# A change to a kernel

A Trainium2 kernel in raw Bass. Each change is traced through the code before it is run; then its result is given, and at the end why.

## The inputs

The reference program's inputs, by name, type and shape:

~~~text
L0_attn_x: float32 [8, 256, 128]
L0_attn_ln1_g: float32 [128]
L0_attn_ln1_b: float32 [128]
L0_attn_ln2_g: float32 [128]
L0_attn_ln2_b: float32 [128]
L0_attn_rms_in_w: float32 [128]
L0_attn_Wq: float32 [128, 128]
L0_attn_Wk: float32 [128, 128]
L0_attn_Wv: float32 [128, 256]
L0_attn_conv_q_w: float32 [128, 4]
L0_attn_conv_k_w: float32 [128, 4]
L0_attn_conv_v_w: float32 [256, 4]
L0_attn_Wa: float32 [128, 4]
L0_attn_dt_bias: float32 [4]
L0_attn_A_log: float32 [4]
L0_attn_Wb: float32 [128, 4]
L0_attn_Wg: float32 [128, 256]
L0_attn_o_norm_w: float32 [64]
L0_attn_Wo: float32 [256, 128]
L0_attn_W2: float32 [128, 128]
L0_attn_b2: float32 [128]
L0_ffn_w_gate: float32 [352, 128]
L0_ffn_w_up: float32 [352, 128]
L0_ffn_w_down: float32 [128, 352]
~~~

## The kernel

This version passes the check below. Parts that the changes do not touch are left out, as marked.

~~~python
from contextlib import ExitStack
import concourse.bass as bass
from concourse import mybir
F32 = mybir.dt.float32
BF16 = mybir.dt.bfloat16
I32 = mybir.dt.int32
U16 = mybir.dt.uint16
ALU = mybir.AluOpType
ACT = mybir.ActivationFunctionType
AX_X = mybir.AxisListType.X
P = 128
NB, T, D = 8, 256, 128
H, KD, VD = 4, 32, 64
CONV = 4
C = 32
NC = T // C
TPB = T // P
NT = NB * TPB
NG = NB * NC
HV = H * VD
KEY = H * KD
FFN = 352
BLOCK = 16
LN_EPS = 1e-5
RMS_EPS = 1e-6
class Steps:
    def __init__(self, eng, sem, base, per):
        self.eng, self.sem, self.base, self.per, self.n = eng, sem, base, per, 0
    def did(self, ins):
        ins.then_inc(self.sem, 1)
        self.n += 1
    def wait(self):
        self.eng.wait_ge(self.sem, self.base + self.n)
    def end(self):
        assert self.n == self.per, (self.n, self.per)
def rsqrt(eng, st, y, x, t):
    st.did(eng.tensor_scalar(t.bitcast(I32), x.bitcast(I32), 1, None, ALU.logical_shift_right))
    st.wait()
    st.did(eng.tensor_scalar(y.bitcast(I32), t.bitcast(I32), -1.0, 1597463007.0, ALU.mult, ALU.add))
    for _ in range(3):
        st.wait()
        st.did(eng.tensor_tensor(t, y, y, ALU.mult))
        st.wait()
        st.did(eng.scalar_tensor_tensor(t, t, -0.5, x, ALU.mult, ALU.mult))
# ... lines 45 to 50 stand in the diff
            return ctx.enter_context(nc.sbuf_tensor(name, shape, dt))
        def ps(name, shape):
            return ctx.enter_context(nc.psum_tensor(name, shape, F32))
        def sem(name):
# ... lines 55 to 139 stand in the diff
            for k, name in enumerate(("ln2_g", "ln2_b")):
                sp.dma_start(keep["ln2"][:, k:k + 1], d[name].rearrange("(p a) -> p a", a=1)).then_inc(late_in, 16)
            sp.wait_ge(pads, 1)
            full = FFN // P
            for k, name in enumerate(("w_gate", "w_up")):
# ... lines 145 to 157 stand in the diff
            for stored in v_stored:
                sp.wait_ge(stored, 16 * NB // 2)
# ... lines 160 to 337 stand in the diff
            return ctx.enter_context(nc.sbuf_tensor(name, shape, dt))
        def ps(name, shape):
            return ctx.enter_context(nc.psum_tensor(name, shape, F32))
        def sem(name):
            return ctx.enter_context(nc.semaphore(name))
        kq, ident, qk_decay, v_sc, scal, lp, tail_c = (
            keep[k] for k in ("kq", "ident", "qk_decay", "v_sc", "scal", "lp", "tail_c"))
        raw = sb("raw", [NG, 2 * H, 2, C])
# ... lines 346 to 359 left out
        n2 = sb("n2", [NG, 2, H * C])
        r2n = sb("r2n", [NG, 2, H * C])
# ... lines 362 to 365 left out
        quant = sb("quant", [NG, 6, H * C])
# ... lines 367 to 382 left out
        own = sem("dve_steps2")
        act_done = sem("act_done2")
        xa_ready = sem("xa_ready")
# ... lines 386 to 403 left out
        half = NC // 2
        @block.sync
        def _(sp):
            sp.dma_start(raw[:, :, :, :].rearrange("g r k i -> g (r k) i"),
                         d["row_scratch"].rearrange("r k (g i) -> g (r k) i", i=C)).then_inc(raw_in, 16)
            sp.dma_start(bias4[:, :], d["dt_bias"].partition_broadcast(NG)).then_inc(raw_in, 16)
            sp.dma_start(alog4[:, :], d["A_log"].partition_broadcast(NG)).then_inc(raw_in, 16)
            for h in range(H):
                sp.dma_start(v_sc[h * C:(h + 1) * C, :, :],
                             d["v_scratch"].rearrange("(g i) (h v) -> h i g v", i=C, h=H)[h]).then_inc(v_in, 16)
            for u_ in range(2):
                sp.wait_ge(m_ready, half * (u_ + 1))
# ... lines 416 to 424 left out
        def _(pool):
# ... lines 426 to 436 left out
            pool.tensor_tensor(v_sc[:, :, :], v_sc[:, :, :],
                               v_scale[:, :].unsqueeze(2).to_broadcast([P, NG, VD]), ALU.mult).then_inc(v_scaled, 1)
        @block.scalar
        def _(act):
            act.wait_ge(raw_in, 48)
            act.activation(nega4[:, :], alog4[:, :], ACT.Exp).then_inc(eb_ready, 1)
            act.activation(eb[:, :, :], raw[:, H:, 0, :], ACT.Exp, scale=-1.0).then_inc(eb_ready, 1)
            act.wait_ge(xa_ready, 1)
            act.activation(u[:, :, :], ax[:, :, :], ACT.Exp, scale=-1.0).then_inc(act_done, 1)
            act.wait_ge(g_ready, 1)
            act.activation(quant[:, 0, :], xa[:, :, :].rearrange("g h i -> g (h i)"), ACT.Exp).then_inc(a_ready, 1)
# ... lines 448 to 462 left out
        def _(pe):
            mm = nc.tensor.matmul
# ... lines 465 to 469 left out
            for k in range(4):
                pe.wait_ge(ai_ready, k + 1)
                mm(ps_a[k][:, :], headone[:, :], ai[:, k * 16:(k + 1) * 16, :], start=True, stop=True).then_inc(a_mm, 1)
# ... lines 473 to 486 left out
        def _(v):
# ... lines 488 to 490 left out
            st.did(v.tensor_reduce(i32[:, :], ident_h, AX_X, ALU.add))
            st.wait()
            st.did(v.tensor_copy(i32z[:, :], i32[:, :]))
            st.did(v.tensor_copy(i32t[:, :].rearrange("p (g i) -> p g i", i=C), i32[:, :].unsqueeze(1).to_broadcast([P, 16, C])))
            st.wait()
            st.did(v.memset(i32z[:, 0:1], 0.0))
            v.wait_ge(raw_in, 48)
            st.did(v.tensor_tensor(xa[:, :, :], raw[:, 0:H, 0, :], bias4[:, :].unsqueeze(2).to_broadcast([NG, H, C]), ALU.add))
# ... lines 499 to 506 stand in the diff
            v.wait_ge(act_done, 1)
            st.did(v.tensor_scalar(den[:, :, :], u[:, :, :], 2.0, None, ALU.add))
            st.wait()
            st.did(v.reciprocal(rden[:, :, :], den[:, :, :]))
            st.wait()
# ... lines 512 to 516 left out
            src, dst = pa, pb
            for k in (15, 13, 11, 9, 7, 5, 3):
                st.wait()
                st.did(v.scalar_tensor_tensor(dst[:, :, :], src[:, :, :], 1.0 / k, s2[:, :, :], ALU.add, ALU.mult))
                src, dst = dst, src
            st.wait()
            st.did(v.scalar_tensor_tensor(dst[:, :, :], src[:, :, :], 1.0, s1[:, :, :], ALU.add, ALU.mult))
            st.did(v.tensor_scalar(ax[:, :, :], xa[:, :, :], 0.0, None, ALU.max))
            st.wait()
            st.did(v.scalar_tensor_tensor(src[:, :, :], dst[:, :, :], 2.0, ax[:, :, :], ALU.mult, ALU.add))
            v.wait_ge(eb_ready, 2)
            st.wait()
            v.scalar_tensor_tensor(xa[:, :, :], src[:, :, :], -1.0, nega4[:, :].unsqueeze(2).to_broadcast([NG, H, C]),
                                   ALU.mult, ALU.mult).then_inc(g_ready, 1)
            st.did(v.tensor_scalar(eb[:, :, :], eb[:, :, :], 1.0, None, ALU.add))
# ... lines 532 to 538 stand in the diff
            v.wait_ge(a_ready, 1)
            v.wait_ge(const, 3 + H)
            st.did(v.tensor_tensor(dec0[:, :], quant[:, 0, :], keep0[:, :], ALU.mult))
            st.wait()
            st.did(v.tensor_tensor(dec1[:, :], quant[:, 0, :], dec0[:, :], ALU.subtract))
            st.wait()
            st.did(v.tensor_tensor_scan(quant[:, 3, :], dec0[:, :], dec1[:, :], 0.0, ALU.mult, ALU.add))
            st.wait()
            v.tensor_copy(quant[:, 5, :].rearrange("g (h i) -> g h i", h=H),
                          quant[:, 3, C - 1::C].unsqueeze(2).to_broadcast([NG, H, C])).then_inc(quant_ready, 1)
# ... lines 549 to 553 left out
            for k in range(4):
                v.tensor_tensor(ai[:, k * 16:(k + 1) * 16, :], scal[:, 0, k * 16:(k + 1) * 16].unsqueeze(2).to_broadcast([P, 16, C]),
                                i32z[:, :].unsqueeze(1).to_broadcast([P, 16, C]), ALU.mult).then_inc(ai_ready, 1)
            for k in range(4):
                v.wait_ge(a_mm, k + 1)
                v.tensor_tensor_scan(decay[:, k * 16:(k + 1) * 16, :].rearrange("p g i -> p (g i)"), ps_a[k][:, :], i32t[:, :],
                                     0.0, ALU.mult, ALU.add).then_inc(decay_ready, 1)
# ... lines 561 to 565 left out
            def matrices(c, s):
                v.wait_ge(k_mm, c + 1)
                pk = ps_k[s][:, :].rearrange("p (b k i) -> p b k i", b=NB, k=2)
# ... lines 569 to 584 left out
def recur(nc, d, keep):
    with ExitStack() as ctx:
        def sb(name, shape, dt=F32):
            return ctx.enter_context(nc.sbuf_tensor(name, shape, dt))
        def ps(name, shape):
            return ctx.enter_context(nc.psum_tensor(name, shape, F32))
        def sem(name):
            return ctx.enter_context(nc.semaphore(name))
        kq, ident, qk_decay, v_sc, scal, lp, tail_c, o_sb = (
# ... lines 594 to 614 left out
        f3 = sb("f3", [P, NG])
        f4 = sb("f4", [P, NG])
# ... lines 617 to 633 left out
        w_ready = sem("w_ready")
# ... lines 635 to 641 left out
        own = sem("dve_steps3")
# ... lines 643 to 684 left out
        def _(act):
# ... lines 686 to 705 left out
            def square(c):
# ... lines 707 to 709 left out
                act.activation(osq[:, :, :], o_sb[:, :, bass.ds(c, 1), :].rearrange("p b c v -> p b (c v)"), ACT.Square).then_inc(osq_ready, 1)
# ... lines 711 to 725 left out
        def _(pe):
            mm = nc.tensor.matmul
            def turn(c, s):
# ... lines 729 to 734 left out
            def step(c, s, m, ahead):
                later = not isinstance(c, int) or c >= 2
                for half in range(2):
                    pe.wait_ge(state_ready, 2 * c + half + 1)
# ... lines 739 to 748 left out
                for half in range(2):
                    pe.wait_ge(r_ready, 2 * c + half + 1)
# ... lines 751 to 756 left out
                for half in range(2):
                    pe.wait_ge(w_ready, 2 * c + half + 1)
# ... lines 759 to 774 left out
        def _(v):
# ... lines 776 to 780 left out
            def step(c, s, last_sum):
                st = Steps(v, own, c * PER, PER)
                bc = lambda q, half: scal[:, q, bass.ds(c * NB + half * HB, HB)].unsqueeze(2).to_broadcast([P, HB, VD])
                for half in range(2):
                    v.wait_ge(ks_mm, 2 * c + half + 1)
                    st.did(v.tensor_tensor(halves(gks, half), ps_c[half][:, :, 0:VD], bc(3, half), ALU.mult))
                for half in range(2):
                    v.wait_ge(own, c * PER + half + 1)
                    vs = v_sc[:, :, :].rearrange("p (b c) v -> p b (c v)", b=NB)[:, half * HB:(half + 1) * HB, bass.ds(c * VD, VD)]
                    v.tensor_tensor(halves(r_sb, half), vs, halves(gks, half), ALU.subtract).then_inc(r_ready, 1)
                for half in range(2):
                    st.did(v.tensor_tensor(halves(faded, half), halves(state, half), bc(5, half), ALU.mult))
                for half in range(2):
                    v.wait_ge(z_mm, 2 * c + half + 1)
                    v.tensor_tensor(halves(wt_sb, half), ps_c[half][:, :, 0:VD],
                                    tail_c[:, bass.ds(c * NB + half * HB, HB)].unsqueeze(2).to_broadcast([P, HB, VD]), ALU.mult)
                    v.tensor_tensor(halves(w_sb, half), ps_c[half][:, :, 0:VD], bc(1, half), ALU.mult).then_inc(w_ready, 1)
                if last_sum:
                    last_sum()
                for half in range(2):
                    v.wait_ge(grow_mm, 2 * c + half + 1)
                    v.wait_ge(own, c * PER + 3 + half)
                    v.tensor_tensor(halves(state, half), halves(faded, half), ps_c[half][:, :, 0:VD], ALU.add).then_inc(state_ready, 1)
# ... lines 804 to 811 left out
            def sum_squares(c):
                v.wait_ge(osq_ready, c + 1)
                v.tensor_reduce(ss[:, bass.ds(c * NB, NB)], osq[:, :, :], AX_X, ALU.add).then_inc(summed, 1)
# ... lines 815 to 820 left out
            st = Steps(v, own, NC * PER, 0)
            v.wait_ge(summed, NC)
            st.did(v.tensor_tensor(f1[:, :], scal[:, 4, :], scal[:, 4, :], ALU.mult))
            st.wait()
            st.did(v.scalar_tensor_tensor(f2[:, :], f1[:, :], 1.0 / VD, ss[:, :], ALU.mult, ALU.mult))
            st.wait()
            st.did(v.tensor_scalar(f1[:, :], f2[:, :], RMS_EPS, None, ALU.add))
# ... lines 828 to 834 stand in the diff
                f = f4[:, :].rearrange("p (c b) -> p b c", c=NC)[:, 2 * g:2 * g + 2, :].unsqueeze(3).to_broadcast([P, 2, NC, VD])
                v.tensor_tensor(o_sb[:, 2 * g:2 * g + 2, :, :], o_sb[:, 2 * g:2 * g + 2, :, :], f, ALU.mult).then_inc(o_scaled, 1)
def layer_factors(v, st, mv, var, fac, shift, tmp):
    st.did(v.tensor_scalar(var[:, :], mv[:, :, 1], LN_EPS, None, ALU.add))
    st.wait()
    rsqrt(v, st, fac[:, :], var[:, :], tmp[:, :])
# ... lines 841 to 848 stand in the diff
            return ctx.enter_context(nc.sbuf_tensor(name, shape, dt))
        def ps(name, shape):
            return ctx.enter_context(nc.psum_tensor(name, shape, F32))
        def sem(name):
            return ctx.enter_context(nc.semaphore(name))
        x_sb, xn, gate, ident, wo, x1, fac, shift = (
            keep[k] for k in ("x", "xn", "gate", "ident", "wo", "x1", "fac", "shift"))
        on = sb("on", [P, 2, TPB, HV])
        og = sb("og", [P, 2, TPB, HV])
        ogT = [sb(f"ogT{i}", [P, TPB, 2, P]) for i in range(2)]
        stats = sb("stats4", [P, NT, 6])
        mv = sb("mv4", [P, NT, 2])
# ... lines 861 to 871 left out
        own = sem("dve_steps4")
        block = ctx.enter_context(nc.Block())
        @block.sync
        def _(sp):
            def load(n, s):
                if not isinstance(n, int) or n >= 2:
                    sp.wait_ge(gated, n - 1)
                sp.dma_start(on[:, s, :, :], d["o_scratch"][bass.ds(n * T, T), :].rearrange("(t p) f -> p t f", p=P)).then_inc(on_in[s], 16)
# ... lines 880 to 885 left out
        def _(pool):
            def weigh(n, s, m):
# ... lines 888 to 890 left out
                pool.tensor_tensor(og[:, s, :, :].rearrange("p t f -> p (t f)"), on[:, s, :, :].rearrange("p t f -> p (t f)"),
                                   gate[:, bass.ds(n * TPB * H, TPB * H), :].rearrange("p a v -> p (a v)"), ALU.mult).then_inc(gated, 1)
            def both(n):
                pool.wait_ge(x1_ready, n + 1)
                dst = x_sb[:, bass.ds(n * TPB, TPB), :]
                pool.tensor_tensor(dst, dst, x1[:, bass.ds(n * TPB, TPB), :], ALU.add).then_inc(x01_ready, 1)
# ... lines 897 to 906 left out
        def _(pe):
            def turn(n, s):
# ... lines 909 to 933 left out
        def _(act):
            def take(n, s):
# ... lines 936 to 938 left out
                act.activation(ogT[s][:, :, :, :], ps_og[s][:, :, :, :], ACT.Copy).then_inc(ogT_ready, 1)
# ... lines 940 to 945 left out
        def _(v):
            def residual(n, s):
# ... lines 948 to 951 left out
                for t in range(TPB):
                    v.bn_stats(stats[:, bass.ds(n * TPB + t, 1), :].rearrange("p a k -> p (a k)"), tile_of(x1, n * TPB + t)).then_inc(own, 1)
# ... lines 954 to 963 left out
def gelu_layer(nc, d, keep):
    with ExitStack() as ctx:
        def sb(name, shape, dt=F32):
            return ctx.enter_context(nc.sbuf_tensor(name, shape, dt))
        def ps(name, shape):
            return ctx.enter_context(nc.psum_tensor(name, shape, F32))
        def sem(name):
            return ctx.enter_context(nc.semaphore(name))
# ... lines 972 to 977 left out
        stats = sb("stats5", [P, NT, 6])
        mv = sb("mv5", [P, NT, 2])
# ... lines 980 to 990 left out
        own = sem("dve_steps5")
        block = ctx.enter_context(nc.Block())
        @block.scalar
        def _(act):
            def normalise(n, s):
                if not isinstance(n, int) or n >= 2:
                    act.wait_ge(h2_mm, n - 1)
                for t in range(TPB):
                    k = n * TPB + t
                    last = act.activation(h2[:, s, t, :], tile_of(x1, k), ACT.Identity,
                                          bias=shift[:, bass.ds(k, 1)], scale=fac[:, bass.ds(k, 1)])
                last.then_inc(h2_ready, 1)
            def affine(n, s):
# ... lines 1004 to 1006 left out
                act.activation(h2T[:, s, :], ps_h[s][:, :], ACT.Identity, bias=ln2[:, 1:2], scale=ln2[:, 0:1]).then_inc(h2T_ready, 1)
# ... lines 1008 to 1032 left out
        def _(pe):
            def turn(n, s):
# ... lines 1035 to 1057 left out
        def _(v):
            def bias(n, s):
# ... lines 1060 to 1090 left out
    st.did(v.tensor_reduce(amax, by(x), AX_X, ALU.max, apply_absolute_value=True))
# ... lines 1092 to 1107 left out
WCH = 3
def feed_forward(nc, d, keep):
    with ExitStack() as ctx:
        def sb(name, shape, dt=F32):
            return ctx.enter_context(nc.sbuf_tensor(name, shape, dt))
        def ps(name, shape):
            return ctx.enter_context(nc.psum_tensor(name, shape, F32))
        def sem(name):
            return ctx.enter_context(nc.semaphore(name))
        x2, ident, fac2, shift2, wf = (keep[k] for k in ("x2", "ident", "fac2", "shift2", "wf"))
# ... lines 1118 to 1149 left out
        hT = sb("hT6", [P, TPB, WCH, P])
# ... lines 1151 to 1156 left out
        own = sem("dve_steps6")
# ... lines 1158 to 1172 left out
        hT_ready = sem("hT_ready6")
# ... lines 1174 to 1216 left out
        def _(act):
            for j in range(2):
                act.wait_ge(wt_mm, j + 1)
                act.activation(wgu[:, j, :], (ps_g, ps_up)[j][0][:, 0:FFN], ACT.Copy).then_inc(wt_ready, 1)
            act.wait_ge(wt_mm, 3)
            act.activation(wdn[:, :, :].rearrange("p c f -> p (c f)"), ps_g[1][:, 0:WCH * P], ACT.Copy).then_inc(wt_ready, 1)
            def normalise(n, s):
                if not isinstance(n, int) or n >= 2:
                    act.wait_ge(y_steps, n * FP4_STEPS - FP4_STEPS)
                for t in range(TPB):
                    k = n * TPB + t
                    last = act.activation(y[:, s, t * D:(t + 1) * D], tile_of(x2, k), ACT.Identity,
                                          bias=shift2[:, bass.ds(k, 1)], scale=fac2[:, bass.ds(k, 1)])
                last.then_inc(y_ready, 1)
            def take_y(n, s):
# ... lines 1232 to 1234 left out
                act.activation(yT[:, s, :, :], ps_y[:, :, :], ACT.Copy).then_inc(yT_ready, 1)
            def silu(n):
                for t in range(TPB):
                    act.wait_ge(gu_mm, n * TPB + t + 1)
                    act.activation(sg[:, t, :], ps_g[t][:, 0:FFN], ACT.Silu).then_inc(sg_ready, 1)
            def take_h(n):
                for t in range(TPB):
                    act.wait_ge(h_mm, n * TPB + t + 1)
                    if not (isinstance(n, int) and n == 0):
                        act.wait_ge(dn_mm, n)
                    act.activation(hT[:, t, :, :], ps_hT[t][:, :, :], ACT.Copy).then_inc(hT_ready, 1)
# ... lines 1246 to 1263 left out
        def _(pe):
            mm = nc.tensor.matmul
            pe.wait_ge(wq_ready, 1)
            for j in range(3):
                dst = (ps_g[0], ps_up[0], ps_g[1])[j]
# ... lines 1269 to 1278 left out
            def gate_up(n, s):
                pe.wait_ge(yT_ready, n + 1)
                for t in range(TPB):
# ... lines 1282 to 1284 left out
                    mm(ps_up[t][:, 0:FFN], yT[:, s, t, :], wgu[:, 1, :], start=True, stop=True).then_inc(gu_mm, 1)
            def turn_h(n, s):
                for t in range(TPB):
                    pe.wait_ge(hq_ready, n * TPB + t + 1)
                    if not (isinstance(n, int) and n == 0):
                        pe.wait_ge(hT_ready, n * TPB + t - 1)
# ... lines 1291 to 1293 left out
            def down(n):
                if not (isinstance(n, int) and n == 0):
                    pe.wait_ge(out_ready, n)
                for t in range(TPB):
                    pe.wait_ge(hT_ready, n * TPB + t + 1)
# ... lines 1299 to 1329 left out
        def _(v):
# ... lines 1331 to 1334 left out
            v.tensor_tensor(w_q[:, :, :].rearrange("p c (g k) -> p (c g) k", k=BLOCK), w_r[:, :].rearrange("p (g k) -> p g k", k=BLOCK),
                            w_scale[:, :].unsqueeze(2).to_broadcast([P, WN // BLOCK, BLOCK]), ALU.mult).then_inc(wq_ready, 1)
# ... lines 1337 to 1361 left out
            def output(n, s, m):
# ... lines 1363 to 1365 left out
                v.tensor_tensor(out_sb[:, s, :, :], x2[:, bass.ds(n * TPB, TPB), :], ps_d[:, :, :], ALU.add).then_inc(out_ready, 1)
# ... lines 1367 to 1378 left out
                output(i * 2 + 1, 1, i)
            multiply(NB - 1)
            round_h(NB - 1, 1)
            output(NB - 2, 0, NB // 2 - 1)
            output(NB - 1, 1, NB // 2 - 1)
# ... lines 1384 to 1390 stand in the diff
    "W2": ("L0_attn_W2", None), "b2": ("L0_attn_b2", None), "w_gate": ("L0_ffn_w_gate", None),
    "w_up": ("L0_ffn_w_up", None), "w_down": ("L0_ffn_w_down", None),
}
def program(nc, d):
    with ExitStack() as ctx:
        def sb(name, shape, dt=F32):
            return ctx.enter_context(nc.sbuf_tensor(name, shape, dt))
        keep = {
            "x": sb("x_sb", [P, NT, D]),
            "xn": sb("xn", [P, NT, D]),
            "gate": sb("gate", [P, NT * H, VD]),
# ... lines 1402 to 1406 left out
            "wf": sb("wf", [P, 3 * WCH, P]),
# ... lines 1408 to 1449 left out
~~~

## The check

Each version is built for the chip and then run in the instruction-level simulator with its race detector on. The run must end, and the outputs must be finite and agree with the reference within bounds. A version can fail by a data race, a semaphore race, a deadlock, NaN or inf, wrong values, a read of memory that it has not written, or a refusal by the build. The simulator fills memory that was never written with NaN and refuses most reads of bytes that still belong to an earlier tile.

## Change 1, to the kernel above

~~~diff
--- before.py
+++ after.py
@@ -45,6 +45,24 @@
         st.wait()
         st.did(eng.scalar_tensor_tensor(y, t, 1.5, y, ALU.add, ALU.mult))
 RSQRT_STEPS = 11
+def tile_of(t, k):
+    return t[:, bass.ds(k, 1), :].rearrange("p a f -> p (a f)")
+def peeled(eng, first, second):
+    first(0, 0, 0)
+    first(1, 1, 0)
+    second(0, 0, 0)
+    first(2, 0, 1)
+    second(1, 1, 0)
+    with eng.Fori(0, NB // 2 - 2) as i:
+        first(i * 2 + 3, 1, i + 1)
+        second(i * 2 + 2, 0, i + 1)
+        first(i * 2 + 4, 0, i + 2)
+        second(i * 2 + 3, 1, i + 1)
+    first(NB - 1, 1, NB // 2 - 1)
+    second(NB - 2, 0, NB // 2 - 1)
+    second(NB - 1, 1, NB // 2 - 1)
+def after(n, k):
+    return not isinstance(n, int) or n >= k
 def project(nc, d, keep):
     with ExitStack() as ctx:
         def sb(name, shape, dt=F32):
@@ -55,85 +73,88 @@
             return ctx.enter_context(nc.semaphore(name))
         x_sb, xn, kq, gate = keep["x"], keep["xn"], keep["kq"], keep["gate"]
         ident, wf = keep["ident"], keep["wf"]
+        G = 2
+        GT = NT // G
         w_raw = sb("w_raw", [P, 2 * KEY + 2 * HV + 2 * H])
-        w_in = sb("w_in", [P, HV + 2 * H])
-        w_kqv = sb("w_kqv", [P, 2 * KEY + HV])
-        w_tap = sb("w_tap", [P, CONV, 2 * KEY + HV])
-        taps = sb("taps", [P, CONV, 2 * KEY + HV])
+        w_in = sb("w_in", [P, 2 * KEY + 2 * HV + 2 * H])
+        w_tap = sb("w_tap", [P, CONV, HV])
+        taps = sb("taps", [P, CONV, HV])
+        kq_taps = sb("kq_taps", [P, 2, CONV])
         rms_col = sb("rms_col", [P, 1])
         ln1 = sb("ln1", [P, 2, D])
         onw = sb("onw", [P, VD])
         headsum = sb("headsum", [P, 2, 2 * H])
-        stats = sb("stats", [P, 2, TPB, 6])
-        mv = sb("mv", [P, 2, TPB, 2])
-        v4 = sb("v4", [P, 2, 2 * TPB])
-        r4 = sb("r4", [P, 2, 2 * TPB])
-        m4 = sb("m4", [P, 2, 2 * TPB])
-        t4 = sb("t4", [P, 2, 2 * TPB])
-        ssq = sb("ssq", [P, 2, TPB])
-        v2 = sb("v2", [P, 2, TPB])
-        r2 = sb("r2", [P, 2, TPB])
-        t2 = sb("t2", [P, 2, TPB])
-        h0 = sb("h0", [P, 2, TPB, D])
-        h1 = sb("h1", [P, 2, TPB, D])
-        hsq = sb("hsq", [P, TPB, D])
+        stats = sb("stats", [P, NT, 6])
+        mv = sb("mv", [P, NT, 2])
+        v4 = sb("v4", [P, 2, NT])
+        r4 = sb("r4", [P, 2, NT])
+        m4 = sb("m4", [P, 2, NT])
+        t4 = sb("t4", [P, 2, NT])
+        ssq = sb("ssq", [P, NT])
+        v2 = sb("v2", [P, NT])
+        r2 = sb("r2", [P, NT])
+        t2 = sb("t2", [P, NT])
+        h0 = sb("h0", [P, NT, D])
+        h1 = sb("h1", [P, NT, D])
+        hsq = sb("hsq", [P, NT, D])
         hr = sb("hr", [P, 2, TPB, D])
         hT = sb("hT", [P, 2, CONV - 1 + T])
-        th_kq = sb("th_kq", [P, 2 * T])
-        th_vg = sb("th_vg", [P, 2, 2 * HV])
+        raw_kq = sb("raw_kq", [P, 2, 2, CONV - 1 + T])
+        acc = sb("acc", [P, 2, 2, T])
         sq = sb("sq", [P, 2, 2 * T])
-        v_out = sb("v_out", [P, 4, HV])
-        g_out = sb("g_out", [P, 2, HV])
+        vg_out = sb("vg_out", [P, 2 * TPB, H, 2, VD])
         rows = sb("rows", [2 * H, 2, NB * T])
         ps_T = [ps(f"ps_T{i}", [P, T]) for i in range(2)]
         ps_kq = [ps(f"ps_kq{i}", [P, 2 * T]) for i in range(2)]
-        ps_vg = [ps(f"ps_vg{i}", [P, 2 * HV]) for i in range(2)]
+        ps_vg = [ps(f"ps_vg{i}", [P, H, 2, VD]) for i in range(2)]
         ps_row = [ps(f"ps_row{i}", [2 * H, 2 * T]) for i in range(2)]
-        x_in = sem("x_in")
+        x_in = [sem(f"x_in{i}") for i in range(G)]
         w_loaded = sem("w_loaded")
+        t_loaded = sem("t_loaded")
+        rms_loaded = sem("rms_loaded")
+        ln1_loaded = sem("ln1_loaded")
         w_ready = sem("w_ready")
         const_ready = sem("const_ready")
+        pads = sem("pads")
+        late_in = sem("late_in")
         dve = sem("dve_steps")
         affine0 = sem("affine0")
-        xc_ready = sem("xc_ready")
+        h0_ready = sem("h0_ready")
         affine = sem("affine")
         sq_done = sem("sq_done")
         hr_ready = sem("hr_ready")
         hT_mm = sem("hT_mm")
         hT_ready = sem("hT_ready")
         kq_mm = sem("kq_mm")
+        raw_ready = sem("raw_ready")
+        conv = sem("conv_steps")
+        kq_ready = sem("kq_ready")
+        kqsq_ready = sem("kqsq_ready")
         vg_mm = sem("vg_mm")
-        th_ready = sem("th_ready")
-        thv_ready = sem("thv_ready")
-        kq_ready = sem("kq_ready")
         vg_ready = sem("vg_ready")
-        kqsq_ready = sem("kqsq_ready")
         row_mm = sem("row_mm")
         row_ready = sem("row_ready")
         gate_ready = sem("gate_ready")
-        v_stored = [sem(f"v_stored{i}") for i in range(4)]
+        v_stored = [sem(f"v_stored{i}") for i in range(2 * TPB)]
         row_stored = sem("row_stored")
-        pads = sem("pads")
-        late_in = sem("late_in")
-        SCAL_AT = 2 * TPB + 5 + RSQRT_STEPS
-        DVE_PER = SCAL_AT + 1 + RSQRT_STEPS
-        LOADS = 16 * (6 + 3 * 1 + 1 + 2 + 1)
+        FAC = 2 * GT + 4 + RSQRT_STEPS
+        RMS = 1 + RSQRT_STEPS
+        CSTEPS = 2 * (CONV - 1)
+        GB = GT // TPB
+        VAT = 2 * KEY
         block = ctx.enter_context(nc.Block())
-        def pipeline(eng, first, second):
-            first(0, 0, 0)
-            first(1, 1, 0)
-            second(0, 0, 0)
-            with eng.Fori(0, NB // 2 - 1) as i:
-                first(i * 2 + 2, 0, i + 1)
-                second(i * 2 + 1, 1, i)
-                first(i * 2 + 3, 1, i + 1)
-                second(i * 2 + 2, 0, i + 1)
-            second(NB - 1, 1, NB // 2 - 1)
         @block.sync
         def _(sp):
             xv = d["x"].rearrange("b (t p) f -> p (b t) f", p=P)
-            for i in range(4):
-                sp.dma_start(x_sb[:, i * NT // 4:(i + 1) * NT // 4, :], xv[:, i * NT // 4:(i + 1) * NT // 4, :]).then_inc(x_in, 16)
+            for g in range(G):
+                for half in range(2):
+                    k = (g * 2 + half) * GT // 2
+                    sp.dma_start(x_sb[:, k:k + GT // 2, :], xv[:, k:k + GT // 2, :]).then_inc(x_in[g], 16)
+            for k, name in enumerate(("ln1_g", "ln1_b")):
+                sp.dma_start(ln1[:, k, :], d[name].partition_broadcast(P)).then_inc(ln1_loaded, 16)
+            sp.dma_start(kq_taps[:, 0, :], d["ck"]).then_inc(t_loaded, 16)
+            sp.dma_start(kq_taps[:, 1, :], d["cq"]).then_inc(t_loaded, 16)
+            sp.dma_start(onw[:, :], d["o_norm_w"].partition_broadcast(P)).then_inc(t_loaded, 16)
             sp.dma_start(keep["wo"][:, :, :], d["Wo"].rearrange("(c p) f -> p c f", p=P)).then_inc(late_in, 16)
             sp.dma_start(keep["w2"][:, :], d["W2"]).then_inc(late_in, 16)
             sp.dma_start(keep["b2"][:, :], d["b2"].partition_broadcast(P)).then_inc(late_in, 16)
@@ -145,13 +166,14 @@
                 sp.dma_start(wf[:, k * WCH:k * WCH + full, :], d[name][0:full * P, :].rearrange("(c p) f -> p c f", p=P)).then_inc(late_in, 16)
                 sp.dma_start(wf[0:FFN - full * P, k * WCH + full, :], d[name][full * P:, :]).then_inc(late_in, 16)
             sp.dma_start(wf[:, 2 * WCH:, :].rearrange("p c k -> p (c k)")[:, 0:FFN], d["w_down"]).then_inc(late_in, 16)
-            def store_v(n, s, m):
-                for t in range(TPB):
-                    sp.wait_ge(vg_ready, n * TPB * 2 + 2 * t + 2)
-                    sp.dma_start(d["v_scratch"][bass.ds((n * TPB + t) * P, P), :], v_out[:, s * 2 + t, :]).then_inc(v_stored[s * 2 + t], 16)
+            def store_v(n, s):
+                for t in range(TPB):
+                    sp.wait_ge(vg_ready, n * TPB + t + 1)
+                    sp.dma_start(d["v_scratch"][bass.ds((n * TPB + t) * P, P), :].rearrange("p (h v) -> p h v", h=H),
+                                 vg_out[:, s * TPB + t, :, 0, :]).then_inc(v_stored[s * TPB + t], 16)
             with sp.Fori(0, NB // 2) as i:
-                store_v(i * 2, 0, i)
-                store_v(i * 2 + 1, 1, i)
+                store_v(i * 2, 0)
+                store_v(i * 2 + 1, 1)
             sp.wait_ge(row_ready, NB)
             sp.dma_start(d["row_scratch"], rows[:, :, :]).then_inc(row_stored, 16)
             sp.wait_ge(row_stored, 16)
@@ -160,178 +182,204 @@
             sp.wait_ge(late_in, 16 * 10)
         @block.gpsimd
         def _(pool):
-            pool.memset(wf[:, WCH - 1::WCH, :], 0.0).then_inc(pads, 1)
             own = Steps(pool, const_ready, 0, 0)
             own.did(pool.memset(ident[:, :], 0.0))
             own.did(pool.memset(hT[:, :, 0:CONV - 1], 0.0))
             own.did(pool.memset(headsum[:, :, :], 0.0))
+            own.did(pool.memset(raw_kq[:, :, :, 0:CONV - 1], 0.0))
             own.wait()
             own.did(pool.affine_select(out=ident[:, :], in_=ident[:, :], compare_op=ALU.not_equal, fill=1.0,
                                        base=0, pattern=[[-1, P]], channel_multiplier=1))
+            pool.memset(wf[:, WCH - 1::WCH, :], 0.0).then_inc(pads, 1)
             for h in range(H):
                 own.wait()
                 own.did(pool.memset(headsum[h * KD:(h + 1) * KD, 0, H + h:H + h + 1], 1.0))
                 own.wait()
                 own.did(pool.memset(headsum[h * KD:(h + 1) * KD, 1, h:h + 1], 1.0))
-            assert own.n == 4 + 2 * H
-            def weigh_gate(n, s, m):
-                for t in range(TPB):
-                    pool.wait_ge(vg_ready, n * TPB * 2 + 2 * t + 2)
-                    pool.tensor_tensor(gate[:, bass.ds((n * TPB + t) * H, H), :],
-                                       g_out[:, t, :].rearrange("p (h v) -> p h v", h=H),
+            assert own.n == 5 + 2 * H
+            own.wait()
+            pool.wait_ge(w_loaded, 16 * 6)
+            pool.wait_ge(rms_loaded, 16 * 2)
+            pool.tensor_scalar(w_in[:, :], w_raw[:, :], rms_col[:, 0:1], None, ALU.mult).then_inc(w_ready, 1)
+            pool.wait_ge(w_ready, 1)
+            for i in range(CONV):
+                pool.tensor_tensor(w_tap[:, i, :], w_in[:, VAT:VAT + HV], taps[:, i, :], ALU.mult).then_inc(w_ready, 1)
+            pool.wait_ge(t_loaded, 16 * 3)
+            def weigh_gate(n, s):
+                for t in range(TPB):
+                    pool.wait_ge(vg_ready, n * TPB + t + 1)
+                    pool.tensor_tensor(gate[:, bass.ds((n * TPB + t) * H, H), :], vg_out[:, s * TPB + t, :, 1, :],
                                        onw[:, :].unsqueeze(1).to_broadcast([P, H, VD]), ALU.mult).then_inc(gate_ready, 1)
             with pool.Fori(0, NB // 2) as i:
-                weigh_gate(i * 2, 0, i)
-                weigh_gate(i * 2 + 1, 1, i)
+                weigh_gate(i * 2, 0)
+                weigh_gate(i * 2 + 1, 1)
         @block.scalar
         def _(act):
             c = 0
             for name, w in (("Wk", KEY), ("Wq", KEY), ("Wv", HV), ("Wg", HV), ("Wa", H), ("Wb", H)):
                 act.dma_start(w_raw[:, c:c + w], d[name]).then_inc(w_loaded, 16)
                 c += w
-            c = 0
-            for name, w in (("ck", KEY), ("cq", KEY), ("cv", HV)):
-                act.dma_start(taps[:, :, c:c + w], d[name].partition_broadcast(P)).then_inc(w_loaded, 16)
-                c += w
-            act.dma_start(rms_col[:, :], d["rms_w"].rearrange("(p a) -> p a", a=1)).then_inc(w_loaded, 16)
-            act.dma_start(ln1[:, 0, :], d["ln1_g"].partition_broadcast(P)).then_inc(w_loaded, 16)
-            act.dma_start(ln1[:, 1, :], d["ln1_b"].partition_broadcast(P)).then_inc(w_loaded, 16)
-            act.dma_start(onw[:, :], d["o_norm_w"].partition_broadcast(P)).then_inc(w_loaded, 16)
-            def norms(n, s, m):
-                act.wait_ge(dve, n * DVE_PER + SCAL_AT)
-                for t in range(TPB):
-                    tile = x_sb[:, bass.ds(n * TPB + t, 1), :].rearrange("p a f -> p (a f)")
-                    act.activation(xn[:, bass.ds(n * TPB + t, 1), :].rearrange("p a f -> p (a f)"), tile, ACT.Identity,
-                                   bias=m4[:, s, t:t + 1], scale=r4[:, s, t:t + 1])
-                    last = act.activation(h0[:, s, t, :], tile, ACT.Identity,
-                                          bias=m4[:, s, TPB + t:TPB + t + 1], scale=r4[:, s, TPB + t:TPB + t + 1])
-                last.then_inc(xc_ready, 1)
-                act.wait_ge(affine, n + 1)
-                for t in range(TPB):
-                    if t or not (isinstance(n, int) and n == 0):
-                        act.wait_ge(sq_done, n * TPB + t)
-                    act.activation(hsq[:, t, :], h1[:, s, t, :], ACT.Square, accum_out=ssq[:, s, t:t + 1]).then_inc(sq_done, 1)
-                act.wait_ge(dve, (n + 1) * DVE_PER)
-                for t in range(TPB):
-                    last = act.activation(hr[:, s, t, :], h1[:, s, t, :], ACT.Identity, scale=r2[:, s, t:t + 1])
+            act.dma_start(rms_col[:, :], d["rms_w"].rearrange("(p a) -> p a", a=1)).then_inc(rms_loaded, 16)
+            act.dma_start(taps[:, :, :], d["cv"].partition_broadcast(P)).then_inc(rms_loaded, 16)
+            def centre(g):
+                act.wait_ge(dve, (g + 1) * FAC)
+                for k in range(g * GT, (g + 1) * GT):
+                    act.activation(h0[:, k, :], x_sb[:, k, :], ACT.Identity,
+                                   bias=m4[:, 1, k:k + 1], scale=r4[:, 1, k:k + 1]).then_inc(h0_ready, 1)
+            def squares(g):
+                for half in range(2):
+                    act.wait_ge(affine, 2 * g + half + 1)
+                    for t in range(half * GT // 2, (half + 1) * GT // 2):
+                        k = g * GT + t
+                        act.activation(hsq[:, k, :], h1[:, k, :], ACT.Square, accum_out=ssq[:, k:k + 1]).then_inc(sq_done, 1)
+            def scaled(n, s, m):
+                if isinstance(n, int) and n < 2:
+                    act.wait_ge(dve, 2 * FAC + (n + 1) * RMS)
+                if after(n, 2):
+                    act.wait_ge(hT_mm, n - 1)
+                for t in range(TPB):
+                    k = n * TPB + t
+                    last = act.activation(hr[:, s, t, :], tile_of(h1, k), ACT.Identity, scale=r2[:, bass.ds(k, 1)])
                 last.then_inc(hr_ready, 1)
+                if isinstance(n, int) and n == 0:
+                    squares(1)
             def silus(n, s, m):
-                act.wait_ge(hT_mm, n + 1)
-                act.activation(hT[:, s, CONV - 1:], ps_T[s][:, :], ACT.Copy).then_inc(hT_ready, 1)
                 act.wait_ge(kq_mm, n + 1)
-                if not (isinstance(n, int) and n == 0):
-                    act.wait_ge(kq_ready, n)
-                act.activation(th_kq[:, :], ps_kq[s][:, :], ACT.Tanh, scale=0.5).then_inc(th_ready, 1)
+                if after(n, 2):
+                    act.wait_ge(conv, n * CSTEPS - CSTEPS)
+                pk = ps_kq[s][:, :].rearrange("p (k t) -> p k t", k=2)
+                act.activation(raw_kq[:, s, :, CONV - 1:], pk, ACT.Copy)
+                for k in range(2):
+                    last = act.activation(acc[:, s, k, :], pk[:, k, :], ACT.Identity, scale=kq_taps[:, k, CONV - 1:CONV])
+                last.then_inc(raw_ready, 1)
                 for t in range(TPB):
                     act.wait_ge(vg_mm, n * TPB + t + 1)
-                    if not (isinstance(n, int) and n == 0):
-                        act.wait_ge(vg_ready, n * TPB * 2 + 2 * t - 2)
-                    act.activation(th_vg[:, t, :], ps_vg[t][:, :], ACT.Tanh, scale=0.5).then_inc(thv_ready, 1)
+                    if after(n, 2):
+                        act.wait_ge(v_stored[s * TPB + t], m * 16)
+                        act.wait_ge(gate_ready, n * TPB + t - 2 * TPB + 1)
+                    act.activation(vg_out[:, s * TPB + t, :, :, :], ps_vg[t][:, :, :, :], ACT.Silu).then_inc(vg_ready, 1)
                     if t == 0:
+                        if after(n, 1):
+                            take_rows(n - 1, 1 - s)
+                        act.wait_ge(conv, n * CSTEPS + CSTEPS)
+                        act.activation(kq[:, :, bass.ds(n * T, T)], acc[:, s, :, :], ACT.Silu).then_inc(kq_ready, 1)
                         act.wait_ge(kq_ready, n + 1)
+                        if after(n, 2):
+                            act.wait_ge(row_mm, n - 1)
                         act.activation(sq[:, s, :].rearrange("p (a t) -> p a t", a=2), kq[:, :, bass.ds(n * T, T)],
                                        ACT.Square).then_inc(kqsq_ready, 1)
+                for t in range(TPB):
+                    k = n * TPB + t
+                    act.activation(tile_of(xn, k), tile_of(x_sb, k), ACT.Identity,
+                                   bias=m4[:, 0, bass.ds(k, 1)], scale=r4[:, 0, bass.ds(k, 1)])
+            def take_rows(n, s):
                 act.wait_ge(row_mm, n + 1)
                 act.activation(rows[:, :, bass.ds(n * T, T)], ps_row[s][:, :].rearrange("p (a t) -> p a t", a=2),
                                ACT.Copy).then_inc(row_ready, 1)
-            pipeline(act, norms, silus)
+            centre(0)
+            squares(0)
+            centre(1)
+            peeled(act, scaled, silus)
+            take_rows(NB - 1, 1)
         @block.vector
         def _(v):
-            v.wait_ge(w_loaded, LOADS)
-            v.tensor_scalar(w_kqv[:, :], w_raw[:, 0:2 * KEY + HV], rms_col[:, 0:1], None, ALU.mult).then_inc(w_ready, 1)
-            v.tensor_scalar(w_in[:, :], w_raw[:, 2 * KEY + HV:], rms_col[:, 0:1], None, ALU.mult).then_inc(w_ready, 1)
-            v.wait_ge(w_ready, 2)
-            for i in range(CONV):
-                v.tensor_tensor(w_tap[:, i, :], w_kqv[:, :], taps[:, i, :], ALU.mult).then_inc(w_ready, 1)
-            def norms(n, s, m):
-                st = Steps(v, dve, n * DVE_PER, DVE_PER)
-                for t in range(TPB):
-                    st.did(v.bn_stats(stats[:, s, t, :], x_sb[:, bass.ds(n * TPB + t, 1), :].rearrange("p a f -> p (a f)")))
-                if not isinstance(n, int) or n >= 2:
-                    v.wait_ge(xc_ready, n - 1)
+            def factors(g, base):
+                st = Steps(v, dve, base, FAC)
+                part = slice(g * GT, (g + 1) * GT)
+                v.wait_ge(x_in[g], 32)
+                for k in range(g * GT, (g + 1) * GT):
+                    st.did(v.bn_stats(stats[:, k, :], x_sb[:, k, :]))
                 st.wait()
-                st.did(v.memset(t4[:, s, 0:1], 0.0))
-                for t in range(TPB):
-                    st.did(v.bn_aggr(mv[:, s, t, :], stats[:, s, t, :]))
+                for k in range(g * GT, (g + 1) * GT):
+                    st.did(v.bn_aggr(mv[:, k, :], stats[:, k, :]))
                 st.wait()
-                st.did(v.tensor_scalar(v4[:, s, 0:TPB], mv[:, s, :, 1], LN_EPS, None, ALU.add))
-                st.did(v.tensor_scalar(v4[:, s, TPB:], mv[:, s, :, 1], 1.0 + LN_EPS, LN_EPS * LN_EPS, ALU.mult, ALU.add))
+                st.did(v.tensor_scalar(v4[:, 0, part], mv[:, part, 1], LN_EPS, None, ALU.add))
+                st.did(v.tensor_scalar(v4[:, 1, part], mv[:, part, 1], 1 + LN_EPS, LN_EPS * LN_EPS, ALU.mult, ALU.add))
                 st.wait()
-                rsqrt(v, st, r4[:, s, :], v4[:, s, :], t4[:, s, :])
+                rsqrt(v, st, r4[:, :, part], v4[:, :, part], t4[:, :, part])
                 st.wait()
                 for k in range(2):
-                    st.did(v.scalar_tensor_tensor(m4[:, s, k * TPB:(k + 1) * TPB], mv[:, s, :, 0], -1.0,
-                                                  r4[:, s, k * TPB:(k + 1) * TPB], ALU.mult, ALU.mult))
-                assert st.n == SCAL_AT
-                v.wait_ge(xc_ready, n + 1)
-                g = lambda k: ln1[:, k, :].unsqueeze(1).to_broadcast([P, TPB, D])
-                v.tensor_tensor(h0[:, s, :, :], h0[:, s, :, :], g(0), ALU.mult).then_inc(affine0, 1)
-                v.wait_ge(affine0, n + 1)
-                if not isinstance(n, int) or n >= 2:
-                    v.wait_ge(hr_ready, n - 1)
-                v.tensor_tensor(h1[:, s, :, :], h0[:, s, :, :], g(1), ALU.add).then_inc(affine, 1)
-                v.wait_ge(sq_done, n * TPB + TPB)
-                st.did(v.tensor_scalar(v2[:, s, :], ssq[:, s, :], 1.0 / D, RMS_EPS, ALU.mult, ALU.add))
+                    st.did(v.scalar_tensor_tensor(m4[:, k, part], mv[:, part, 0], -1.0, r4[:, k, part], ALU.mult, ALU.mult))
+                st.end()
+            def affines(g):
+                row = lambda k: ln1[:, k, :].unsqueeze(1).to_broadcast([P, GT // 2, D])
+                for half in range(2):
+                    part = slice(g * GT + half * GT // 2, g * GT + (half + 1) * GT // 2)
+                    v.wait_ge(h0_ready, g * GT + (half + 1) * GT // 2)
+                    v.tensor_tensor(h0[:, part, :], h0[:, part, :], row(0), ALU.mult).then_inc(affine0, 1)
+                    v.wait_ge(affine0, 2 * g + half + 1)
+                    v.tensor_tensor(h1[:, part, :], h0[:, part, :], row(1), ALU.add).then_inc(affine, 1)
+            def rms(g, base):
+                st = Steps(v, dve, base, RMS)
+                part = slice(g * GT, (g + 1) * GT)
+                v.wait_ge(sq_done, (g + 1) * GT)
+                st.did(v.tensor_scalar(v2[:, part], ssq[:, part], 1.0 / D, RMS_EPS, ALU.mult, ALU.add))
                 st.wait()
-                rsqrt(v, st, r2[:, s, :], v2[:, s, :], t2[:, s, :])
+                rsqrt(v, st, r2[:, part], v2[:, part], t2[:, part])
                 st.end()
-            def silus(n, s, m):
-                v.wait_ge(th_ready, n + 1)
-                v.scalar_tensor_tensor(kq[:, :, bass.ds(n * T, T)], th_kq[:, :].rearrange("p (a t) -> p a t", a=2), 1.0,
-                                       ps_kq[s][:, :].rearrange("p (a t) -> p a t", a=2), ALU.add, ALU.mult).then_inc(kq_ready, 1)
-                for t in range(TPB):
-                    v.wait_ge(thv_ready, n * TPB + t + 1)
-                    if not isinstance(n, int) or n >= 2:
-                        v.wait_ge(v_stored[s * 2 + t], m * 16)
-                    if not (isinstance(n, int) and n == 0):
-                        v.wait_ge(gate_ready, n * TPB + t - 1)
-                    for k, dst in ((0, v_out[:, s * 2 + t, :]), (1, g_out[:, t, :])):
-                        part = slice(k * VD, (k + 1) * VD)
-                        v.scalar_tensor_tensor(dst.rearrange("p (h v) -> p h v", h=H),
-                                               th_vg[:, t, :].rearrange("p (h v) -> p h v", h=H)[:, :, part], 1.0,
-                                               ps_vg[t][:, :].rearrange("p (h v) -> p h v", h=H)[:, :, part],
-                                               ALU.add, ALU.mult).then_inc(vg_ready, 1)
-            v.wait_ge(x_in, 64)
-            pipeline(v, norms, silus)
+            def take_h(n, s, m):
+                v.wait_ge(hT_mm, n + 1)
+                if after(n, 2):
+                    v.wait_ge(vg_mm, n * TPB - TPB)
+                v.tensor_copy(hT[:, s, CONV - 1:], ps_T[s][:, :]).then_inc(hT_ready, 1)
+                if isinstance(n, int) and n == 0:
+                    rms(1, 2 * FAC + RMS)
+            def convolve(n, s, m):
+                v.wait_ge(raw_ready, n + 1)
+                for i in range(CONV - 1):
+                    for k in range(2):
+                        if i:
+                            v.wait_ge(conv, n * CSTEPS + 2 * i + k - 1)
+                        v.scalar_tensor_tensor(acc[:, s, k, :], raw_kq[:, s, k, i:i + T], kq_taps[:, k, i:i + 1], acc[:, s, k, :],
+                                               ALU.mult, ALU.add).then_inc(conv, 1)
+            factors(0, 0)
+            v.wait_ge(ln1_loaded, 32)
+            affines(0)
+            factors(1, FAC)
+            rms(0, 2 * FAC)
+            affines(1)
+            peeled(v, take_h, convolve)
         @block.tensor
         def _(pe):
             mm = nc.tensor.matmul
-            pe.wait_ge(const_ready, 4 + 2 * H)
+            pe.wait_ge(const_ready, 5 + 2 * H)
             def turn(n, s, m):
                 pe.wait_ge(hr_ready, n + 1)
-                if not isinstance(n, int) or n >= 2:
+                if after(n, 2):
                     pe.wait_ge(hT_ready, n - 1)
                 for t in range(TPB):
                     last = nc.tensor.transpose(ps_T[s][:, t * P:(t + 1) * P], hr[:, s, t, :], ident[:, :])
                 last.then_inc(hT_mm, 1)
             def products(n, s, m):
-                later = not (isinstance(n, int) and n == 0)
                 pe.wait_ge(hT_ready, n + 1)
-                if not isinstance(n, int) or n >= 2:
-                    pe.wait_ge(kq_ready, n - 1)
+                if isinstance(n, int) and n == 0:
+                    pe.wait_ge(w_ready, 1 + CONV)
+                if after(n, 2):
+                    pe.wait_ge(raw_ready, n - 1)
                 for k in range(2):
+                    last = mm(ps_kq[s][:, k * T:(k + 1) * T], w_in[:, k * KEY:(k + 1) * KEY], hT[:, s, CONV - 1:],
+                              start=True, stop=True)
+                last.then_inc(kq_mm, 1)
+                if after(n, 2):
+                    pe.wait_ge(row_ready, n - 1)
+                mm(ps_row[s][:, 0:T], w_in[:, VAT + 2 * HV:], hT[:, s, CONV - 1:], start=True, stop=True)
+                for t in range(TPB):
+                    if after(n, 1):
+                        pe.wait_ge(vg_ready, n * TPB + t - TPB + 1)
                     for i in range(CONV):
-                        last = mm(ps_kq[s][:, k * T:(k + 1) * T], w_tap[:, i, k * KEY:(k + 1) * KEY], hT[:, s, i:i + T],
-                                  start=(i == 0), stop=(i == CONV - 1))
-                last.then_inc(kq_mm, 1)
-                if not isinstance(n, int) or n >= 2:
-                    pe.wait_ge(row_ready, n - 1)
-                mm(ps_row[s][:, 0:T], w_in[:, HV:], hT[:, s, CONV - 1:], start=True, stop=True)
-                for t in range(TPB):
-                    if later:
-                        pe.wait_ge(vg_ready, n * TPB * 2 + 2 * t - 2)
-                    out = ps_vg[t][:, :].rearrange("p (h v) -> p h v", h=H)
-                    for i in range(CONV):
-                        mm(out[:, :, 0:VD], hT[:, s, t * P + i:t * P + i + P], w_tap[:, i, 2 * KEY:],
+                        mm(ps_vg[t][:, :, 0, :], hT[:, s, t * P + i:t * P + i + P], w_tap[:, i, :],
                            start=(i == 0), stop=(i == CONV - 1))
-                    mm(out[:, :, VD:], hT[:, s, t * P + CONV - 1:t * P + CONV - 1 + P], w_in[:, 0:HV],
+                    mm(ps_vg[t][:, :, 1, :], hT[:, s, t * P + CONV - 1:t * P + CONV - 1 + P], w_in[:, VAT + HV:VAT + 2 * HV],
                        start=True, stop=True).then_inc(vg_mm, 1)
+                    if t == 0 and after(n, 1):
+                        norms(n - 1, 1 - s)
+            def norms(n, s):
                 pe.wait_ge(kqsq_ready, n + 1)
                 for k in range(2):
                     last = mm(ps_row[s][:, T:], headsum[:, k, :], sq[:, s, k * T:(k + 1) * T], start=(k == 0), stop=(k == 1))
                 last.then_inc(row_mm, 1)
-            pe.wait_ge(w_ready, 2 + CONV)
-            pipeline(pe, turn, products)
+            peeled(pe, turn, products)
+            norms(NB - 1, 1)
 def chunk(nc, d, keep):
     with ExitStack() as ctx:
         def sb(name, shape, dt=F32):
@@ -499,8 +547,8 @@
             st.wait()
             st.did(v.scalar_tensor_tensor(ax[:, :, :], xa[:, :, :], -1.0, xa[:, :, :], ALU.mult, ALU.max))
             st.wait()
-            v.tensor_scalar(n2[:, 0, :].rearrange("g (h i) -> g h i", h=H), raw[:, 0:H, 1, :], 4 * RMS_EPS, None, ALU.add).then_inc(xa_ready, 1)
-            st.did(v.tensor_scalar(n2[:, 1, :].rearrange("g (h i) -> g h i", h=H), raw[:, H:, 1, :], 4 * RMS_EPS, None, ALU.add))
+            v.tensor_scalar(n2[:, 0, :].rearrange("g (h i) -> g h i", h=H), raw[:, 0:H, 1, :], RMS_EPS, None, ALU.add).then_inc(xa_ready, 1)
+            st.did(v.tensor_scalar(n2[:, 1, :].rearrange("g (h i) -> g h i", h=H), raw[:, H:, 1, :], RMS_EPS, None, ALU.add))
             v.wait_ge(xa_ready, 1)
             st.wait()
             rsqrt(v, st, r2n[:, :, :], n2[:, :, :], tn[:, :, :])
@@ -532,7 +580,7 @@
             st.wait()
             st.did(v.reciprocal(beta[:, :, :], eb[:, :, :]))
             st.did(v.tensor_tensor(tn[:, 1, :], r2n[:, 1, :], r2n[:, 1, :], ALU.mult))
-            st.did(v.scalar_tensor_tensor(quant[:, 2, :], n2[:, 1, :], 0.5, r2n[:, 1, :], ALU.mult, ALU.mult))
+            st.did(v.tensor_tensor(quant[:, 2, :], n2[:, 1, :], r2n[:, 1, :], ALU.mult))
             st.did(v.tensor_scalar(quant[:, 4, :], r2n[:, 0, :], KD ** -0.5, None, ALU.mult))
             st.wait()
             st.did(v.tensor_tensor(quant[:, 1, :], tn[:, 1, :], beta[:, :, :].rearrange(flat), ALU.mult))
@@ -828,7 +876,7 @@
             st.wait()
             rsqrt(v, st, f3[:, :], f1[:, :], f2[:, :])
             st.wait()
-            st.did(v.scalar_tensor_tensor(f4[:, :], f3[:, :], 0.5, scal[:, 4, :], ALU.mult, ALU.mult))
+            st.did(v.tensor_tensor(f4[:, :], f3[:, :], scal[:, 4, :], ALU.mult))
             st.wait()
             v.wait_ge(o_ready, NC)
             for g in range(4):
@@ -841,8 +889,6 @@
     st.wait()
     st.did(v.scalar_tensor_tensor(shift[:, :], mv[:, :, 0], -1.0, fac[:, :], ALU.mult, ALU.mult))
 FACTOR_STEPS = RSQRT_STEPS + 2
-def tile_of(t, k):
-    return t[:, bass.ds(k, 1), :].rearrange("p a f -> p (a f)")
 def attend_out(nc, d, keep):
     with ExitStack() as ctx:
         def sb(name, shape, dt=F32):
@@ -1384,7 +1430,7 @@
 INPUTS = {
     "x": ("L0_attn_x", None), "Wq": ("L0_attn_Wq", None), "Wk": ("L0_attn_Wk", None), "Wv": ("L0_attn_Wv", None),
     "Wg": ("L0_attn_Wg", None), "Wa": ("L0_attn_Wa", None), "Wb": ("L0_attn_Wb", None),
-    "cq": ("L0_attn_conv_q_w", "T"), "ck": ("L0_attn_conv_k_w", "T"), "cv": ("L0_attn_conv_v_w", "T"),
+    "cq": ("L0_attn_conv_q_w", None), "ck": ("L0_attn_conv_k_w", None), "cv": ("L0_attn_conv_v_w", "T"),
     "rms_w": ("L0_attn_rms_in_w", None), "ln1_g": ("L0_attn_ln1_g", None), "ln1_b": ("L0_attn_ln1_b", None),
     "ln2_g": ("L0_attn_ln2_g", None), "ln2_b": ("L0_attn_ln2_b", None), "o_norm_w": ("L0_attn_o_norm_w", None),
     "dt_bias": ("L0_attn_dt_bias", None), "A_log": ("L0_attn_A_log", None), "Wo": ("L0_attn_Wo", None),
~~~

### Trace

1. Diff, in order.
- Hunk 1: adds `tile_of`, the schedule `peeled` and the test `after`.
- Hunk 2, buffers: group-wide `stats`…`hsq` over NT, new `kq_taps`, `raw_kq`, `acc`, `vg_out`, `ps_vg` reshaped; new semaphores `t_loaded`, `rms_loaded`, `ln1_loaded`, `raw_ready`, `conv`, `h0_ready`, two `x_in`.
- Hunk 2, sync: x loaded in 4 DMAs on two semaphores; `ln1`, `kq_taps`, `onw` loaded here.
- Hunk 3 (sync): the last load and `store_v` reading `vg_out`.
- Hunk 4: the bodies of gpsimd, scalar, vector and tensor. Weight scaling moves to gpsimd; the key/query convolution moves from matmuls to VectorE.
- Later hunks: factors 4, 0.5 and 0.5 dropped in `n2`, `quant[:, 2]`, `f4`; `tile_of` moved; `cq`, `ck` no longer transposed.

2. Does `peeled` cover every index once? With NB = 8 the loop runs i = 0, 1. First: 0, 1, 2, then 3, 4, then 5, 6, then 7. Second: 0, 1, then 2, 3, then 4, 5, then 6, 7. Slots are n mod 2 and the second's m is n // 2 throughout: n = 4 is (4, 0, 2), n = 7 is (7, 1, 3). Sound.

3. Do the step counts hold? GT = 8. `factors` does 8 bn_stats, 8 bn_aggr, 2 scalars, 11 rsqrt steps, 2 shifts = 31; FAC = 16 + 4 + 11 = 31. `rms` does 1 + 11 = 12 = RMS. Gpsimd `own`: 4 memsets, 1 select, 8 headsum writes = 13 = 5 + 2H, which PE awaits. All agree.

4. Could the start-up chain deadlock?
- VectorE: `factors(0)`, `affines(0)` (h0_ready 4, 8), `factors(1)`, `rms(0)` (sq_done 8), `affines(1)` (h0_ready 16), then `take_h(0)`.
- ScalarE: `centre(0)` at dve 31, `squares(0)` at affine 1, 2, `centre(1)` at dve 62, then `scaled(0)` at dve 74, followed by `squares(1)` at affine 3, 4, then `scaled(1)` at dve 86.
- `rms(1)` sits after `take_h(0)`'s copy, and needs hT_mm 1, which comes from `scaled(0)`, and sq_done 16, which comes from `squares(1)`. Neither needs dve 86, so the chain moves.

5. Slots of `hr`, `ps_T`, `hT`. `scaled(2)` awaits hT_mm 1, so turn(0) has read slot 0. `turn(2)` awaits hT_ready 1. `take_h(2)` awaits vg_mm 2, the last matmul of products(0), and MATMULs complete in program order, so its earlier readers of `hT` are done. For n = 7: hT_mm 6, hT_ready 6, vg_mm 12. Closed.

6. Convolution. CSTEPS = 6. For n = 0: i = 0 raises conv to 1, 2; i = 1 awaits 1, 2; i = 2 awaits 3, 4; ScalarE's Silu awaits 6. For n = 2 ScalarE awaits conv 6 before refilling `raw_kq` and `acc` slot 0, so convolve(0) has finished. For n = 7 it awaits 36, convolve(5) done. The pad `raw_kq[:, :, :, 0:CONV - 1]` is written by gpsimd under const_ready 13, which PE awaits ahead of kq_mm, and VectorE comes after that through raw_ready. The pads are ordered.

7. The other operand of those instructions is `kq_taps`. Who orders its load before its first read? The writers are `sp.dma_start(kq_taps[:, 0, :], d["ck"]).then_inc(t_loaded, 16)` and its `cq` twin. The only wait on that semaphore in the block is gpsimd's `pool.wait_ge(t_loaded, 16 * 3)`. ScalarE reads with `scale=kq_taps[:, k, CONV - 1:CONV]` in `silus`, and VectorE with `kq_taps[:, k, i:i + 1]` in `convolve`. An indirect order through gpsimd remains possible and needs following.

8. For n = 0, ScalarE reads `kq_taps` after `kq_mm >= 1`. PE raises that after hT_ready 1, `pe.wait_ge(w_ready, 1 + CONV)` = 5 and const_ready 13. Gpsimd raises w_ready to 1 with the `w_in` scale and to 5 with four `w_tap` products, all issued before its wait on t_loaded; before them it awaited w_loaded 96 and rms_loaded 32 only. So w_ready 5 carries nothing about t_loaded. What gpsimd signals after that wait is `gate_ready`; ScalarE awaits it only under `after(n, 2)`, and VectorE never does in this stage. The first two batches lie outside it.

9. Could another load stand in for it? VectorE awaits `ln1_loaded` 32 and `x_in`; both sets are issued earlier on the sync queue than the `kq_taps` loads. The Trainium skill's DMA page says that DMAs through one engine or queue are not ordered and that completion is known only by the full semaphore count. Sync's own wait on `pads` says nothing about these loads, and nothing sync signals afterwards reaches ScalarE before silus(0). The DMA writes of `kq_taps` and the reads in silus(0) and convolve(0) are therefore unordered. In time the small load would probably land long before, so stale NaN is less likely than a detector report.

10. The remaining loads. `w_raw` has 6 DMAs on w_loaded, awaited at 96; `rms_col` and `taps` at 32; `onw` is read by gpsimd after t_loaded 48; `ln1` by VectorE after 32; `late_in` still totals 10 DMAs. These are all covered.

11. Output slots. For n = 2, t = 0, ScalarE awaits v_stored[0] 16 and gate_ready 1, both readers of `vg_out` slot 0; for n = 7, t = 1, v_stored[3] 48 and gate_ready 12. PE reuses `ps_vg[t]` after vg_ready 2(n - 1) + t + 1. `ps_row[s]` waits row_ready n - 1, with norms(n - 1) in the other bank. `sq` slot reuse awaits row_mm n - 1. Each `ps_vg` group's value columns end before the gate columns' start flag, so clearing bits costs nothing.

12. Values. Silu replaces (tanh + 1)·x, twice silu, so keys, queries, v and gate halve; dropping 4, 0.5 and 0.5 matches. `ck` as [128, 4] fits `kq_taps[:, 0, :]`, four taps per partition. No value fault shows.

13. Forecast: schedule, counts and slots hold, but the `kq_taps` loads have no ordering wait before ScalarE's and VectorE's first reads. This is missing on every schedule, so the race detector should report a data race between the load and `silus(0)`. A NaN from an unfinished load is the lesser possibility.

Verdict before the run: it fails with a data race (chance of passing: 5 in 100).

### Result

The version failed with a data race.

~~~text
RaceCondition: Single-core race (core 0)
READ(kq_taps) without proper synchronization with prior op WRITE(kq_taps) that updates t_loaded to 16, but this READ only waited on t_loaded >= 0. The prior op is SDMA packets on HWDGE queue of SP (qSPDynamicHW) engines 0,1,2,3,4,5,6,7,8,9,10,11,12,13,14,15 (#6 on engine 0).
Prior Instruction I-58 :  SP DMACopy out=[dt.float32@kq_taps_set:[[8, 128], [1, 4]]] in=[dt.float32@ck_set:[[4, 128], [1, 4]]] queue=qSPDynamicHW mode=Copy oob_is_err=True cce_op=AluOpType.bypass single_packet=False ant_dge_precooked=True  update:S[t_loaded]+=16
Current Instruction I-291 : ACT Activation out=[dt.float32@acc_set:[[1024, 128], [1, 256]]] in=[dt.float32@ps_kq0_set:[[512, 128], [1, 256]], 0, dt.float32@kq_taps_set+3:[[8, 128], [1, 1]], 0] func=ActivationFunctionType.Identity 
~~~

## Trying a fix

Steps 7 to 9 found this fault. I-58 is sync's `ck` load, adding 16 to `t_loaded`; I-291 is ScalarE's first `acc` activation in `silus(0)`, reading `kq_taps` at offset 3 with only `t_loaded >= 0` behind it. `convolve(0)` lacks the wait too. Both readers need the full 48.

~~~diff
--- before.py
+++ after.py
@@ -280,4 +280,5 @@
             squares(0)
             centre(1)
+            act.wait_ge(t_loaded, 16 * 3)
             peeled(act, scaled, silus)
             take_rows(NB - 1, 1)
@@ -339,4 +340,5 @@
             rms(0, 2 * FAC)
             affines(1)
+            v.wait_ge(t_loaded, 16 * 3)
             peeled(v, take_h, convolve)
         @block.tensor
~~~

Three loads raise `t_loaded` to 48, so each new wait covers every byte of `kq_taps` before ScalarE's scale operand and VectorE's taps are read. Sync issues those loads before its first wait, `pads`, so no cycle can form, and no step count changes. The wait stands outside the loop and holds for every batch. What remains is a second fault hidden behind the first, in the slots or in the values; the recount of both shows none. Chance of passing: 86 in 100.

The patched version passed the check.

The run confirms that waiting for all three loads removes the race; the patched version was not run on a chip. The patch cures the fault but adds more order than needed. "Both readers need the full 48" is true of the count, yet VectorE needs no wait of its own, since `raw_ready` follows ScalarE's wait. That wait holds back nothing further: `take_h(0)` awaits `hT_mm`, which follows `scaled(0)` and so already follows ScalarE's wait. The extra order comes from ScalarE's wait, which stands ahead of `scaled(0)`, although that reads no taps. It could stand inside `silus(0)`, before the first `acc` activation. This placement was not run.

## Why change 1 failed

The deciding rule is the Trainium skill's DMA page: data has landed only once the full semaphore count has arrived, and neither queue nor engine orders it earlier.

Before the change all the taps were loaded under `w_loaded`, and VectorE awaited `LOADS`, 208, before using them; PE received them through `w_ready`.

A chip would be exposed too: nothing stops it from multiplying by stale taps, though the small early load has likely landed by then (not run).

The trace in hindsight. The forecast of the trace was right. Steps 7 and 8 decided it, and both hold; step 13 named the very pair that was reported. FAC recounts to 31, RMS to 12, `const_ready` to 13, the `conv` wait for n = 7 to 36, and the gate wait there to 12. Step 9's timing remark, that the load would "probably land long before", was a guess and stays not run. The patched version differs by two waits and touches no slot or value, so its pass supports the closings in steps 4, 5, 6, 11 and 12 for the simulator; it settles nothing about the chip.

To carry over. When a change moves loads to another queue under a new semaphore, check that every engine reading the buffer waits for its full count, directly or through a signal raised after such a wait; another engine's late wait does not cover them.
